# A change to a kernel

A Trainium2 kernel in raw Bass for eight cores. Each change is traced through the code before it is run; then its result is given, and at the end why.

## The inputs

From the reference program:

~~~python
kernel_name = 'mk_metaformer_d1_conv_nhwc512_r4_8652d1'
~~~

The reference program's inputs, by name, type and shape, before any split over the cores:

~~~text
x: float32 [32, 56, 56, 128]
L0_conv_w1: float32 [1, 1, 128, 64]
L0_conv_g1: float32 [64]
L0_conv_b1: float32 [64]
L0_conv_m1: float32 [64]
L0_conv_v1: float32 [64]
L0_conv_w2: float32 [3, 3, 2, 64]
L0_conv_g2: float32 [64]
L0_conv_b2: float32 [64]
L0_conv_m2: float32 [64]
L0_conv_v2: float32 [64]
L0_conv_w3: float32 [1, 1, 64, 128]
L0_conv_g3: float32 [128]
L0_conv_b3: float32 [128]
L0_conv_m3: float32 [128]
L0_conv_v3: float32 [128]
L0_ffn_Wa: float32 [3, 40, 40]
L0_ffn_ba: float32 [3, 40]
L0_ffn_Ws: float32 [3, 40, 40]
L0_ffn_bs: float32 [3, 40]
~~~

## The kernel

This version passes the check below. Parts that the changes do not touch are left out, as marked.

~~~python
from contextlib import ExitStack
import numpy as np
import concourse.bass as bass
from concourse import mybir
F32 = mybir.dt.float32
BF16 = mybir.dt.bfloat16
ALU = mybir.AluOpType
ACT = mybir.ActivationFunctionType
AX_X = mybir.AxisListType.X
P = 128
CORES = 8
BATCH_ALL, HEIGHT, WIDTH, C = 32, 56, 56, 128
BATCH = BATCH_ALL // CORES
CM = 64
HALF = CM // 2
PAIRS = BATCH // 2
NJ, NQ = 7, 8
NPAIR = (NJ + 1) // 2
NK, NO = 4, 2
RING = HEIGHT // (NK * NO)
GROUPS = PAIRS * RING
NT = NJ * P
NH = NT // NO
WPAD = 2
WROW = NJ * NQ * 2
WSLOT = WPAD + WROW
WLEN = RING * NK * WSLOT + 2 * WPAD
WIN_ROWS = (1, 2, 0, 3)
GE = 40
UNITS = 3
U0 = GE + 1
U1 = GE + 2
FW = 32
FB = UNITS * FW
NB = 3
NOUT = 6
H1_COL = (0, 3 * P, 2 * P)
YROWS = 32
YSTEP = 11
NIBBLE = 16
BN_EPS = 0.001
LN1_EPS, LN2_EPS = 1e-6, 1e-5
ROUND = float(2 ** 23)
BIG = float(2 ** 100)
F_NIB, F_HI, F_MID, F_LO, F_ONE, F_OFF = 0, 9, 15, 19, 21, 24
BEHIND = 5
ACT_TILES, ACT_FIRST, FIRST = 3, 2, 5
LAST_FREE = 3
FIRST_TILES = 4
WARM = 8
KEEP_WARM = 5
STEPS = GROUPS + 12
FILLED, FEATURED, DRAINS, LAST_ROWS, LAST_CONV = 6, 9, 14, 17, 19
N_VAR = 1
N_LN = N_VAR + 4
N_RS = 3
N_FEAT = 17
F_READ = 5
N_PICK = 2
N_POST = 8
K_ID, K_W16, K_IOTA, K_EPS, K_NHALF, K_PART = 0, 128, 176, 192, 206, 207
K_END = K_PART + 3
E_BN = K_END
E_W1 = E_BN + 4 * 4
EARLY = E_W1 + CM
# ... lines 66 to 70 left out
LATE = L_L2 + (2 * NB - 1) * YROWS
def build(nc, x, early, late, out):
    ctx = ExitStack()
    with ctx:
        def sb(name, shape, dt=F32):
            return ctx.enter_context(nc.sbuf_tensor(name, shape, dt))
        def sem(name):
            return ctx.enter_context(nc.semaphore(name))
# ... lines 79 to 85 left out
        l0_raw = late_sb[0:FB, L_L0:L_L1]
        l1_sb = late_sb[0:UNITS * U0, L_L1:L_L2].rearrange("p (s n) -> p s n", s=2)
        l2_sb = late_sb[0:UNITS * U1, L_L2:LATE].rearrange("p (b n) -> p b n", n=YROWS)
        warm = sb("warm", [P, 1])
        bn_scale = sb("bn_scale", [P, 4])
# ... lines 91 to 130 left out
        ft_sb = sb("ft_sb", [FB, 2, NB * P], BF16)
        h0_sb = sb("h0_sb", [UNITS * U0, 3, 4 * P])
        h1_sb = sb("h1_sb", [UNITS * U1, 5 * P])
        yt_sb = sb("yt_sb", [NB * YROWS, P])
        both = sb("both", [P, 2, NJ, 3, 2])
        ysel = sb("ysel", [P, 2, NJ, 3])
# ... lines 137 to 141 left out
        pt = ctx.enter_context(nc.psum_tensor("pt", [P, 1024], F32))
        p3 = ctx.enter_context(nc.psum_tensor("p3", [P, 1024], F32))
        p1 = ctx.enter_context(nc.psum_tensor("p1", [P, 512], F32))
        p2 = ctx.enter_context(nc.psum_tensor("p2", [P, 512], F32))
        ph0 = ctx.enter_context(nc.psum_tensor("ph0", [P, 512], F32))
        pm = ctx.enter_context(nc.psum_tensor("pm", [P, 512], F32))
        pyt = p1[0:NB * YROWS, 0:P]
        py = pt[:, NT:NT + NB * YROWS]
        early_loaded = sem("early_loaded")
        late_loaded = sem("late_loaded")
# ... lines 152 to 171 left out
        h2_ready = sem("h2_ready")
        c3_psum = sem("c3_psum")
        x1_steps = sem("x1_steps")
        feat_steps = sem("feat_steps")
        ft_psum = sem("ft_psum")
        ft_ready = sem("ft_ready")
        h0_psum = sem("h0_psum")
        h0_ready = sem("h0_ready")
        h1_psum = sem("h1_psum")
        h1_ready = sem("h1_ready")
        yt_psum = sem("yt_psum")
        yt_ready = sem("yt_ready")
        y_psum = sem("y_psum")
        base_ready = sem("base_ready")
        z_act_ready = sem("z_act_ready")
        pick_steps = sem("pick_steps")
        post_steps = [sem(f"post_steps{n}") for n in range(2)]
        BN3_DIAG = 3
        CONV3_SETUP = BN3_DIAG + 1 + 2 * NO
        N_SETUP = CONV3_SETUP + 9 + UNITS + 2
        N_BN = 5
        N_CLEARED = 7
        BN_SCALE1, BN_SCALE2, BN_SCALE3 = 0, 2, 3
        def at(g, count, stage, *part):
            if 0 <= g < count:
                stage(g, *part)
        def act_tiles(g):
            return ACT_FIRST if 1 <= g < FIRST else ACT_TILES
        def feature_rows(g):
            return (p2 if g >= GROUPS - LAST_FREE else ph0)[0:FB, 0:NB * P // 2].bitcast(BF16)
        def layer0_bank(g, c):
            if c == 2 and g == GROUPS - 1:
                return p3[:, 0:512]
            return p3[:, 512:1024] if c == 1 and g >= GROUPS - LAST_FREE else ph0
        def layer1_rows(c):
            bank, first, n = ((p1, 0, 2 * P), (pm, 2 * P, 2 * P), (pm, P, P))[c]
            return bank[0:UNITS * U1, first:first + n]
        with nc.Block() as block:
            @block.sync
            def _(sp):
                def load(g):
                    pair, v = divmod(g, RING)
                    if g >= RING:
                        sp.wait_ge(x1_steps, 2 * (g - RING + 1))
                    if g == 0:
                        sp.dma_start(x_sb[:, v, 0:FIRST_TILES].rearrange("p j c -> p (j c)"), x[g, :, 0:C * FIRST_TILES]).then_inc(x_begun, 16)
                        sp.dma_start(x_sb[:, v, FIRST_TILES:NJ].rearrange("p j c -> p (j c)"), x[g, :, C * FIRST_TILES:NT]).then_inc(x_loaded[v], 16)
                        return
                    if g == 1:
                        sp.wait_ge(x_begun, 16)
                    elif g < 5:
                        sp.wait_ge(x_loaded[g - 2], 16)
                    if g == 4:
                        sp.dma_start(late_sb[:], late).then_inc(late_loaded, 16)
                    sp.dma_start(x_sb[:, v].rearrange("p j c -> p (j c)"), x[g]).then_inc(x_loaded[v], 16)
                def copy_rows(g):
                    pair, v = divmod(g, RING)
                    sp.wait_ge(win_ready, 2 * g + 2)
                    k = NK * v
                    n = NK - 1 if v == RING - 1 else NK
                    sp.dma_start(win[CM:CM + HALF, :, WSLOT * (k + 1):WSLOT * (k + 1 + n)],
                                 win[HALF:CM, :, WSLOT * k:WSLOT * (k + n)]).then_inc(rows_copied[v], 16)
                    n = 1 if v == 0 else 0
                    sp.dma_start(win[CM + HALF:P, :, WSLOT * (k - 1 + n):WSLOT * (k + NK - 1)],
                                 win[0:HALF, :, WSLOT * (k + n):WSLOT * (k + NK)]).then_inc(rows_copied[v], 16)
                def store(g):
                    pair, v = divmod(g, RING)
                    sp.wait_ge(post_steps[g % 2], N_POST * (g // 2 + 1))
                    sp.dma_start(out[g], o_sb[:, v].rearrange("p j c -> p (j c)")).then_inc(out_stored[v], 16)
                for step in range(STEPS):
                    if step < FILLED:
                        at(step, GROUPS, load)
                        at(step - 4, GROUPS, copy_rows)
                    elif step < DRAINS:
                        at(step - 4, GROUPS, copy_rows)
                        at(step, GROUPS, load)
                        at(step - 11, GROUPS, store)
                    else:
                        at(step - 4, GROUPS, copy_rows)
                        at(step - 11, GROUPS, store)
                for v in range(RING):
                    sp.wait_ge(out_stored[v], 16 * PAIRS)
            @block.tensor
            def _(pe):
                def warm_up(_):
                    for n in range(WARM):
                        nc.tensor.matmul(pm[:].rearrange("p (n c) -> p n c", c=P), ones[:], ones[:, None, :].to_broadcast([P, 4, P]),
                                         start=True, stop=True)
                def keep_warm(_):
                    nc.tensor.matmul(pm[:, 0:2 * P].rearrange("p (n c) -> p n c", c=P), ones[:], ones[:, None, :].to_broadcast([P, 2, P]),
                                     start=True, stop=True)
                pe.wait_ge(rings_cleared, 1)
                warm_up(0)
                pe.wait_ge(early_loaded, 16)
                def spread_conv3(_):
                    pe.wait_ge(setup_steps, BN3_DIAG)
                    nc.tensor.matmul(p3[:, 0:2 * C], ones[:], diag[:], start=True, stop=True).then_inc(bn3_psum, 1)
                def transpose(g):
                    v = g % RING
                    pe.wait_ge(z_ready, g + 1)
                    pe.wait_ge(z_act_ready, g + 1)
                    if g >= 1:
                        pe.wait_ge(zt_ready, g)
                    shown = g - 8
                    if shown >= 0:
                        pe.wait_ge(pick_steps, N_PICK * shown + 1)
                    for j in range(NJ):
                        last = nc.tensor.transpose(pt[:, P * j:P * j + P], z_sb[:, v, j], ident)
                    last.then_inc(zt_psum, 1)
                def conv1(g):
# ... lines 282 to 285 left out
                    if g >= 6:
                        pe.wait_ge(h1_ready, 2 * (g - 6) + 1)
                    shown = min(g - 7, GROUPS - 1)
                    if shown >= 0:
                        pe.wait_ge(yt_ready, shown + 1)
                    for h in range(2):
                        for o in range(NO):
                            b = NO * h + o
                            last = nc.tensor.matmul(p1[32 * b:32 * b + 32, 0:NH].rearrange("p (j a) -> p j a", j=NJ),
                                                    w1_sb[:, HALF * h:HALF * h + HALF], zt_sb[:, v, :, 64 * o:64 * o + 64],
                                                    start=True, stop=True)
                    last.then_inc(c1_psum, 1)
                def conv2(g, dx):
                    pair, v = divmod(g, RING)
                    if dx == 0:
# ... lines 301 to 307 left out
                        if g >= 1:
                            pe.wait_ge(h2_ready, 2 * g)
                    first = WSLOT * NK * v + WPAD + 2 * dx
                    for h in range(2):
                        rows = win[:, h, first:first + NK * WSLOT].rearrange("p (k a) -> p k a", a=WSLOT)[:, :, 0:WROW]
                        for o in range(NO):
                            b = NO * o + h
                            last = nc.tensor.matmul(p2[32 * b:32 * b + 32, 0:NH].rearrange("p (k a) -> p k a", k=NK),
                                                    v2_sb[:, h, dx + 1, HALF * o:HALF * o + HALF], rows,
                                                    start=(dx == 0), stop=(dx == -1))
                    if dx == -1:
                        last.then_inc(c2_psum, 1)
                def conv3(g):
                    v = g % RING
                    pe.wait_ge(h2_ready, 2 * (g + 1))
                    if g == 0:
                        pe.wait_ge(setup_steps, CONV3_SETUP)
                    if g >= 1:
                        pe.wait_ge(x1_steps, 2 * g - 1)
                    for j in range(NJ):
                        for o in range(NO):
                            last = nc.tensor.matmul(p3[CM * o:CM * o + CM, P * j:P * j + P], h2_sb[:, j, o], w3_sb[:, o],
                                                    start=True, stop=True)
                    last.then_inc(c3_psum, 1)
                def features(g):
                    v = g % RING
                    pe.wait_ge(feat_steps, N_FEAT * (g + 1))
                    if g == 0:
                        pe.wait_ge(setup_steps, N_SETUP)
                    if g >= GROUPS - LAST_FREE:
                        pe.wait_ge(h2_ready, 2 * GROUPS)
                        pe.wait_ge(ft_ready, g)
                    elif g >= 1:
                        pe.wait_ge(h0_ready, 3 * g)
                    for b in range(NB):
                        last = nc.tensor.transpose(feature_rows(g)[:, P * b:P * b + P], feat[:, v, FB * b:FB * b + FB], ident_bf[:])
                    last.then_inc(ft_psum, 1)
                def cols(c):
                    return (0, 2 * P) if c < 2 else (2 * P, P)
                def layer0(g, c):
                    v = g % RING
                    if c == 0:
                        pe.wait_ge(ft_ready, g + 1)
                    if c > 0 and g >= GROUPS - LAST_FREE:
                        if c == 1 or g == GROUPS - 1:
                            pe.wait_ge(x1_steps, 2 * GROUPS - 1)
                        else:
                            pe.wait_ge(h0_ready, 3 * g + 1)
                    elif c > 0 or g >= 1:
                        pe.wait_ge(h0_ready, 3 * g + c)
                    lo, n = cols(c)
                    for p in range(2):
                        last = nc.tensor.matmul(layer0_bank(g, c)[0:UNITS * U0, n * p:n * p + n], l0_sb[:, c, p], ft_sb[:, g % 2, lo:lo + n],
                                                start=True, stop=True)
                    last.then_inc(h0_psum, 1)
                def layer1(g, c):
                    if c == 0 and g >= 1:
                        pe.wait_ge(yt_ready, g)
                    if c == 1 and g >= 1:
                        pe.wait_ge(h1_ready, 2 * g)
                    pe.wait_ge(h0_ready, 3 * g + c + 1)
                    lo, n = cols(c)
                    for p in range(2):
                        last = nc.tensor.matmul(layer1_rows(c), l1_sb[:, p], h0_sb[:, c, n * p:n * p + n],
                                                start=(p == 0), stop=(p == 1))
                    last.then_inc(h1_psum, 1)
                def layer2(g):
                    v = g % RING
                    pe.wait_ge(h1_ready, 2 * g + 2)
                    if g >= 1:
                        pe.wait_ge(yt_ready, g)
                    newest = min(g + 6, GROUPS - 1)
                    if newest >= 0:
                        pe.wait_ge(win_ready, 2 * (newest + 1))
                    for c, b in ((0, 0), (0, 1), (2, 2), (1, 0), (1, 1)):
                        w = l2_sb[:, 2 * b + (c if b < 2 else 0)]
                        last = nc.tensor.matmul(pyt[YROWS * b:YROWS * (b + 1)], w, h1_sb[:, H1_COL[c] + P * (b % 2):H1_COL[c] + P * (b % 2) + P],
                                                start=(c != 1), stop=(c != 0), skip_group_check=True)
                    last.then_inc(yt_psum, 1)
                def outputs(g):
                    v = g % RING
                    pe.wait_ge(yt_ready, g + 1)
                    if g >= 1:
                        pe.wait_ge(pick_steps, N_PICK * (g - 1) + 1)
                    t = min(g + 7, GROUPS - 1)
                    if t >= 0:
                        pe.wait_ge(zt_ready, t + 1)
                    nc.tensor.transpose(py, yt_sb[:], ident[0:NB * YROWS, 0:NB * YROWS]).then_inc(y_psum, 1)
                for step in range(STEPS):
                    if step < FILLED:
                        at(step - 2, GROUPS, transpose)
                        at(step - 5, GROUPS, conv2, 0)
                        at(step - 5, GROUPS, conv2, 1)
                        at(step - 3, 1, spread_conv3)
                        at(step - 5, GROUPS, conv2, -1)
                        at(step - 2, KEEP_WARM, keep_warm)
                        at(step - 2, GROUPS, conv1)
                        at(step - 2, KEEP_WARM - 2, keep_warm)
                        at(step - 5, GROUPS, conv3)
                    elif step < LAST_ROWS:
                        at(step - 8, GROUPS, features)
# ... lines 409 to 412 left out
                        at(step - 5, GROUPS, conv2, -1)
                        at(step - 9, GROUPS, layer2)
                        at(step - 2, GROUPS, transpose)
                        at(step - 2, KEEP_WARM, keep_warm)
# ... lines 417 to 419 left out
                        at(step - 8, GROUPS, layer0, 1)
                        at(step - 8, GROUPS, layer1, 0)
                        at(step - 8, GROUPS, layer0, 2)
                        at(step - 8, GROUPS, layer1, 1)
                        if step < LAST_ROWS - 1:
                            at(step - 8, GROUPS, layer1, 2)
                    elif step < LAST_CONV:
                        at(step - 8, GROUPS, features)
                        at(step - 5, GROUPS, conv2, 0)
                        at(step - 5, GROUPS, conv2, 1)
                        at(step - 5, GROUPS, conv2, -1)
                        at(step - 9, GROUPS, layer1, 2)
                        at(step - 8, GROUPS, layer0, 0)
                        at(step - 5, GROUPS, conv3)
                        at(step - 9, GROUPS, layer2)
                        at(step - 8, GROUPS, layer0, 1)
                        at(step - 8, GROUPS, layer1, 0)
                        at(step - 9, GROUPS, outputs)
                        at(step - 8, GROUPS, layer0, 2)
                        at(step - 8, GROUPS, layer1, 1)
                    elif step == LAST_CONV:
                        at(step - 8, GROUPS, features)
                        at(step - 9, GROUPS, layer1, 2)
                        at(step - 8, GROUPS, layer0, 0)
                        at(step - 8, GROUPS, layer0, 1)
                        at(step - 9, GROUPS, layer2)
                        at(step - 8, GROUPS, layer1, 0)
                        at(step - 9, GROUPS, outputs)
                        at(step - 8, GROUPS, layer0, 2)
                        at(step - 7, GROUPS, features)
                        at(step - 8, GROUPS, layer1, 1)
                    elif step == LAST_CONV + 1:
                        at(step - 8, GROUPS, layer0, 0)
                        at(step - 8, GROUPS, layer0, 1)
                        at(step - 9, GROUPS, layer1, 2)
                        at(step - 9, GROUPS, layer2)
                        at(step - 8, GROUPS, layer1, 0)
                        at(step - 8, GROUPS, layer0, 2)
                        at(step - 9, GROUPS, outputs)
                        at(step - 8, GROUPS, layer1, 1)
                    elif step == LAST_CONV + 2:
                        at(step - 8, GROUPS, features)
                        at(step - 9, GROUPS, layer1, 2)
                        at(step - 8, GROUPS, layer0, 0)
                        at(step - 8, GROUPS, layer0, 1)
                        at(step - 8, GROUPS, layer0, 2)
                        at(step - 9, GROUPS, layer2)
                        at(step - 8, GROUPS, layer1, 0)
                        at(step - 9, GROUPS, outputs)
                        at(step - 8, GROUPS, layer1, 1)
                    elif step == LAST_CONV + 3:
                        at(step - 9, GROUPS, layer1, 2)
                        at(step - 9, GROUPS, layer2)
                        at(step - 9, GROUPS, outputs)
            @block.scalar
            def _(act):
                act.dma_start(early_sb[:], early).then_inc(early_loaded, 16)
                act.wait_ge(warm_ready, 1)
                nc.scalar.activation(warm[:], warm[:], ACT.Sqrt)
                def zt_out(g):
                    v = g % RING
                    act.wait_ge(zt_psum, g + 1)
                    if g >= RING:
                        act.wait_ge(c1_psum, g - RING + 1)
                    nc.scalar.copy(zt_sb[:, v].rearrange("p j t -> p (j t)"), pt[:, 0:NT]).then_inc(zt_ready, 1)
                def win_out(g, h):
                    v = g % RING
                    if h == 0:
                        act.wait_ge(c1_psum, g + 1)
                        if g == 0:
                            act.wait_ge(bn_folded, N_BN)
                            act.wait_ge(rings_cleared, N_CLEARED)
                        if g >= RING - 1:
                            act.wait_ge(c2_psum, g - RING + 2)
                    block = slice(CM * h, CM * h + CM)
                    dst = win[0:CM, h, WSLOT * NK * v:WSLOT * NK * (v + 1)].rearrange("p (k a) -> p k a", a=WSLOT)[:, :, WPAD:]
                    nc.scalar.activation(dst, p1[block, 0:NH].rearrange("p (a k) -> p k a", k=NK), ACT.Relu,
                                         scale=bn_scale[block, BN_SCALE1 + h:BN_SCALE1 + h + 1],
                                         bias=bn_bias[block, BN_SCALE1 + h:BN_SCALE1 + h + 1]).then_inc(win_ready, 1)
                def h2_out(g):
                    v = g % RING
                    act.wait_ge(c2_psum, g + 1)
                    if g >= 1:
                        act.wait_ge(c3_psum, g)
                    for o in range(NO):
                        rows = slice(CM * o, CM * o + CM)
                        nc.scalar.activation(h2_sb[rows, :, o].rearrange("p j (a k) -> p j a k", k=NK),
                                             p2[rows, 0:NH].rearrange("p (k j a) -> p j a k", k=NK, j=NJ), ACT.Relu,
                                             scale=bn_scale[rows, BN_SCALE2:BN_SCALE2 + 1],
                                             bias=bn_bias[rows, BN_SCALE2:BN_SCALE2 + 1]).then_inc(h2_ready, 1)
                def normalise_act(g, part):
                    v = g % RING
                    if part == 0:
                        act.wait_ge(rs_steps, N_RS * (g + 1))
                        if g >= RING:
                            act.wait_ge(x1_steps, 2 * (g - RING + 1))
                    for j in range(act_tiles(g) - 1) if part == 0 else range(act_tiles(g) - 1, act_tiles(g)):
                        last = nc.scalar.activation(z_sb[:, v, j], x_sb[:, v, j], ACT.Identity,
                                                    scale=rs_sb[:, v, 0, j:j + 1], bias=rs_sb[:, v, 1, j:j + 1])
                    if part == 1:
                        last.then_inc(z_act_ready, 1)
                def ft_out(g):
                    v = g % RING
                    act.wait_ge(ft_psum, g + 1)
                    if g >= 2:
                        act.wait_ge(h0_psum, 3 * (g - 1))
                    nc.scalar.copy(ft_sb[:, g % 2], feature_rows(g)).then_inc(ft_ready, 1)
                def h0_out(g, c):
                    v = g % RING
                    n = 4 * P if c < 2 else 2 * P
                    act.wait_ge(h0_psum, 3 * g + c + 1)
                    if g >= 1:
                        act.wait_ge(h1_psum, 3 * (g - 1) + c + 1)
                    nc.scalar.activation(h0_sb[:, c, 0:n], layer0_bank(g, c)[0:UNITS * U0, 0:n], ACT.Relu).then_inc(h0_ready, 1)
                def h1_out(g, part):
                    bank, first, lo, n = ((p1, 0, 0, 2 * P), (pm, P, 2 * P, 3 * P))[part]
                    act.wait_ge(h1_psum, 3 * g + (1, 3)[part])
                    if g >= 1:
                        act.wait_ge(yt_psum, g)
                    nc.scalar.activation(h1_sb[:, lo:lo + n], bank[0:UNITS * U1, first:first + n], ACT.Relu).then_inc(h1_ready, 1)
                def yt_out(g):
                    v = g % RING
                    act.wait_ge(yt_psum, g + 1)
                    if g >= 1:
                        act.wait_ge(y_psum, g)
                    nc.scalar.copy(yt_sb[:], pyt).then_inc(yt_ready, 1)
                def roots(n):
                    w = n % RING
                    act.wait_ge(ln_steps, N_LN * n + N_VAR)
                    nc.scalar.activation(std[:], veps[:, w], ACT.Sqrt).then_inc(std_ready, 1)
                for step in range(STEPS):
                    if step < FILLED:
                        at(step - 2, GROUPS, normalise_act, 0)
                        at(step - 2, GROUPS, normalise_act, 1)
                        if step < FILLED - 1:
                            at(step - 1, GROUPS + BEHIND, roots)
                        at(step - 3, GROUPS, win_out, 0)
                        at(step - 3, GROUPS, win_out, 1)
                        at(step - 2, GROUPS, zt_out)
                        if step == FILLED - 1:
                            at(step - 1, GROUPS + BEHIND, roots)
                        at(step - 5, GROUPS, h2_out)
                    elif step < LAST_ROWS:
                        if step == FILLED:
                            at(step - 2, GROUPS, normalise_act, 0)
                        at(step - 8, GROUPS, ft_out)
                        at(step - 3, GROUPS, win_out, 0)
                        at(step - 3, GROUPS, win_out, 1)
                        at(step - 2, GROUPS, normalise_act, 1)
                        at(step - 5, GROUPS, h2_out)
                        at(step - 8, GROUPS, h0_out, 0)
                        at(step - 1, GROUPS + BEHIND, roots)
                        at(step - 2, GROUPS, zt_out)
                        at(step - 9, GROUPS, yt_out)
                        at(step - 8, GROUPS, h0_out, 1)
                        at(step - 8, GROUPS, h1_out, 0)
                        at(step - 8, GROUPS, h0_out, 2)
                        at(step - 1, GROUPS, normalise_act, 0)
                        if step < LAST_ROWS - 1:
                            at(step - 8, GROUPS, h1_out, 1)
                    elif step < LAST_CONV:
                        at(step - 8, GROUPS, ft_out)
                        at(step - 5, GROUPS, h2_out)
                        at(step - 9, GROUPS, h1_out, 1)
                        at(step - 8, GROUPS, h0_out, 0)
                        at(step - 1, GROUPS + BEHIND, roots)
                        at(step - 9, GROUPS, yt_out)
                        at(step - 8, GROUPS, h0_out, 1)
                        at(step - 8, GROUPS, h1_out, 0)
                        at(step - 8, GROUPS, h0_out, 2)
                    elif step == LAST_CONV:
                        at(step - 8, GROUPS, ft_out)
                        at(step - 9, GROUPS, h1_out, 1)
                        at(step - 8, GROUPS, h0_out, 0)
                        at(step - 8, GROUPS, h0_out, 1)
                        at(step - 9, GROUPS, yt_out)
                        at(step - 8, GROUPS, h1_out, 0)
                        at(step - 8, GROUPS, h0_out, 2)
                        at(step - 7, GROUPS, ft_out)
                    elif step == LAST_CONV + 1:
                        at(step - 2, GROUPS + BEHIND, roots)
                        at(step - 8, GROUPS, h0_out, 0)
                        at(step - 9, GROUPS, h1_out, 1)
                        at(step - 8, GROUPS, h0_out, 1)
                        at(step - 9, GROUPS, yt_out)
                        at(step - 8, GROUPS, h1_out, 0)
                        at(step - 8, GROUPS, h0_out, 2)
                    elif step == LAST_CONV + 2:
                        at(step - 8, GROUPS, ft_out)
                        at(step - 9, GROUPS, h1_out, 1)
                        at(step - 8, GROUPS, h0_out, 0)
                        at(step - 8, GROUPS, h0_out, 1)
                        at(step - 9, GROUPS, yt_out)
                        at(step - 8, GROUPS, h0_out, 2)
                        at(step - 8, GROUPS, h1_out, 0)
                    elif step == LAST_CONV + 3:
                        at(step - 9, GROUPS, h1_out, 1)
                        at(step - 9, GROUPS, yt_out)
            @block.gpsimd
            def _(pool):
                nc.gpsimd.memset(ones[:], 1.0).then_inc(rings_cleared, 1)
                pads = win[:, :, WSLOT:-WSLOT - 2 * WPAD].rearrange("p h (k a) -> p h k a", a=WSLOT)[:, :, :, 0:WPAD]
                nc.gpsimd.memset(pads, 0.0).then_inc(rings_cleared, 1)
                nc.gpsimd.memset(win[:, :, 0:WSLOT], 0.0).then_inc(rings_cleared, 1)
                nc.gpsimd.memset(win[:, :, -WSLOT - 2 * WPAD:], 0.0).then_inc(rings_cleared, 1)
                nc.gpsimd.memset(feat[:], 0.0).then_inc(rings_cleared, 1)
                nc.gpsimd.memset(h2_sb[:], 0.0).then_inc(rings_cleared, 1)
                nc.gpsimd.memset(l0_sb[:], 0.0).then_inc(rings_cleared, 1)
                pool.wait_ge(early_loaded, 16)
                gain, shift, mean, var = (bn_sb[:, n] for n in range(4))
                nc.gpsimd.tensor_scalar(bn_tmp[:], var, 1.0, BN_EPS, ALU.mult, ALU.add).then_inc(bn_folded, 1)
                pool.wait_ge(bn_folded, 1)
                nc.gpsimd.tensor_tensor(bn_bias[:], bn_tmp[:], neg_half.to_broadcast([P, 4]), ALU.pow).then_inc(bn_folded, 1)
                pool.wait_ge(bn_folded, 2)
                nc.gpsimd.tensor_tensor(bn_scale[:], bn_bias[:], gain, ALU.mult).then_inc(bn_folded, 1)
                pool.wait_ge(bn_folded, 3)
                nc.gpsimd.tensor_tensor(bn_tmp[:], bn_scale[:], mean, ALU.mult).then_inc(bn_folded, 1)
                pool.wait_ge(bn_folded, 4)
                nc.gpsimd.tensor_tensor(bn_bias[:], shift, bn_tmp[:], ALU.subtract).then_inc(bn_folded, 1)
                def scales(n):
                    w = n % RING
                    pool.wait_ge(ln_steps, N_LN * (n + 1))
                    nc.gpsimd.tensor_scalar(rs_sb[:, w, 3].rearrange("p (n j) -> p n j", n=2), stats[:, w, :, 0:NJ, 1], -1.0, 1.0,
                                            ALU.mult, ALU.mult).then_inc(rs_steps, 1)
                    nc.gpsimd.tensor_scalar(rs_sb[:, w, 2], rs_sb[:, w, 0], 1.0, 1.0, ALU.mult, ALU.add).then_inc(rs_steps, 1)
                    pool.wait_ge(rs_steps, N_RS * n + 1)
                    nc.gpsimd.tensor_tensor(rs_sb[:, w, 1], rs_sb[:, w, 0], rs_sb[:, w, 3], ALU.mult).then_inc(rs_steps, 1)
                def base_pool(g, part):
                    v = g % RING
                    w = (v + BEHIND) % RING
                    if part == 0:
                        pool.wait_ge(rs_steps, N_RS * (g + BEHIND + 1))
                        pool.wait_ge(feat_steps, N_FEAT * g + F_READ)
                    half = NJ // 2
                    for j in range(half) if part == 0 else range(half, NJ):
                        last = nc.gpsimd.tensor_scalar(o_sb[:, v, j], o_sb[:, v, j], rs_sb[:, w, 2, NJ + j:NJ + j + 1],
                                                       rs_sb[:, w, 1, NJ + j:NJ + j + 1], ALU.mult, ALU.add)
                    if part == 1:
                        last.then_inc(base_ready, 1)
                def normalise(g):
                    v = g % RING
                    pool.wait_ge(rs_steps, N_RS * (g + 1))
                    if g >= RING:
                        pool.wait_ge(x1_steps, 2 * (g - RING + 1))
                    pool.nop(nofuse=True)
                    for j in range(act_tiles(g), NJ):
                        last = nc.gpsimd.tensor_scalar(z_sb[:, v, j], x_sb[:, v, j], rs_sb[:, v, 0, j:j + 1],
                                                       rs_sb[:, v, 1, j:j + 1], ALU.mult, ALU.add)
                    last.then_inc(z_ready, 1)
                for step in range(STEPS):
# ... lines 670 to 677 left out
                    elif step == DRAINS:
# ... lines 679 to 681 left out
                        at(step - 7, GROUPS, base_pool, 1)
                    else:
                        at(step, GROUPS + BEHIND, scales)
                        if step < DRAINS + 3:
                            for part in range(2):
                                base_pool(2 * step - 22, part)
                            for part in range(2):
                                base_pool(2 * step - 21, part)
                        else:
                            at(step - 5, GROUPS, base_pool, 0)
                            at(step - 5, GROUPS, base_pool, 1)
            @block.vector
            def _(dve):
# ... lines 695 to 697 left out
                def fold_conv3(_):
                    dve.wait_ge(bn_folded, N_BN)
                    nc.vector.tensor_scalar(diag[:, 0:C], ident, bn_scale[:, BN_SCALE3:BN_SCALE3 + 1], None, ALU.mult).then_inc(setup_steps, 1)
                    nc.vector.tensor_scalar(diag[:, C:2 * C], ident, bn_bias[:, BN_SCALE3:BN_SCALE3 + 1], None, ALU.mult).then_inc(setup_steps, 1)
                def split_conv3(_):
                    k = BN3_DIAG
                    dve.wait_ge(late_loaded, 16)
                    dve.wait_ge(rings_cleared, N_CLEARED)
                    dve.wait_ge(bn3_psum, 1)
                    nc.vector.tensor_tensor(w3_sb[:], w3_raw[:, None, :].to_broadcast([P, NO, C]),
                                            p3[:, None, 0:C].to_broadcast([P, NO, C]), ALU.mult).then_inc(setup_steps, 1)
                    dve.wait_ge(setup_steps, k + 1)
                    for o in range(NO):
                        row = CM * (1 - o)
                        nc.vector.tensor_copy(w3_sb[row:row + 1, o], p3[row:row + 1, C:2 * C]).then_inc(setup_steps, 1)
                        nc.vector.memset(h2_sb[row:row + 1, :, o], 1.0).then_inc(setup_steps, 1)
                def split_layer0(_):
# ... lines 715 to 737 left out
                    to += [(0, l0_sb[0:FW, 2, :, U0 * a:U0 * a + U0], 2 * a, 2) for a in range(2)]
                    for row, dst, first, n in to:
                        rows, cols = slice(row, row + FW), slice(U0 * first, U0 * (first + n))
                        nc.vector.scalar_tensor_tensor(dst, part[rows, 2, cols].rearrange("p (s n) -> p s n", n=U0), pick[2][rows],
                                                       wide[rows, cols].rearrange("p (s n) -> p s n", n=U0),
                                                       ALU.mult, ALU.add).then_inc(setup_steps, 1)
                def pair_of(tiles, i):
                    if 2 * i + 1 < NJ:
                        return tiles[:, 2 * i:2 * i + 2].rearrange("p t c -> p c t")
                    return tiles[:, 2 * i, :, None].to_broadcast([P, C, 2])
                def stats1(g, i):
                    pair, v = divmod(g, RING)
                    if g == 0 and i == 0:
                        dve.wait_ge(x_begun, 16)
                    if i == (FIRST_TILES // 2 if g == 0 else 0):
                        dve.wait_ge(x_loaded[v], 16 * (pair + 1))
                    last = nc.vector.bn_stats(stats[:, v, 0, 2 * i:2 * i + 2].rearrange("p t s -> p (t s)"), pair_of(x_sb[:, v], i))
                    if i == NPAIR - 1:
                        last.then_inc(stats1_taken, 1)
                def stats2(g, i):
                    v = g % RING
                    if i == 0:
                        dve.wait_ge(x1_steps, 2 * (g + 1))
                    last = nc.vector.bn_stats(stats[:, (v + BEHIND) % RING, 1, 2 * i:2 * i + 2].rearrange("p t s -> p (t s)"),
                                              pair_of(o_sb[:, v], i))
                    if i == NPAIR - 1:
                        last.then_inc(stats2_taken, 1)
                def moments(n):
                    w = n % RING
                    if n == 0:
                        dve.wait_ge(early_loaded, 16)
                    dve.wait_ge(stats1_taken, min(n, GROUPS - 1) + 1)
                    if n >= BEHIND:
                        dve.wait_ge(stats2_taken, n - BEHIND + 1)
                    if n >= RING:
                        dve.wait_ge(z_ready, n - RING + 1)
                        dve.wait_ge(z_act_ready, n - RING + 1)
                    nc.vector.scalar_tensor_tensor(veps[:, w].rearrange("p (n j) -> p n j", n=2), stats[:, w, :, 0:NJ, 2], 1.0 / C,
                                                   eps.rearrange("p (n j) -> p n j", n=2), ALU.mult, ALU.add).then_inc(ln_steps, 1)
                def inverse(n, part):
# ... lines 778 to 785 left out
                    elif part == 2:
                        dve.wait_ge(ln_steps, k + 2)
                        nc.vector.tensor_tensor(near_one[:], half_sq[:], veps[:, w], ALU.mult).then_inc(ln_steps, 1)
                    else:
                        dve.wait_ge(ln_steps, k + 3)
                        old = n - RING - BEHIND
# ... lines 792 to 794 left out
                def residual(g, part):
                    pair, v = divmod(g, RING)
                    z = z_sb[:, v].rearrange("p j c -> p (j c)")
                    if part == 0:
                        dve.wait_ge(c3_psum, g + 1)
                        nc.vector.tensor_tensor(z, p3[:, 0:NT], z, ALU.add).then_inc(x1_steps, 1)
                    else:
                        dve.wait_ge(x1_steps, 2 * g + 1)
                        if g >= RING:
                            dve.wait_ge(out_stored[v], 16 * pair)
                        nc.vector.scalar_tensor_tensor(o_sb[:, v].rearrange("p j c -> p (j c)"), z, 0.0, x_sb[:, v].rearrange("p j c -> p (j c)"),
                                                       ALU.max, ALU.add).then_inc(x1_steps, 1)
                def features(g, part):
# ... lines 808 to 812 left out
                    def spread(ap, n):
                        return ap[:, :, :, None].to_broadcast([P, NJ, ap.shape[2], n])
                    def each(ap, n):
                        return ap[:, :, None].to_broadcast([P, NJ, n])
# ... lines 817 to 851 left out
                    elif part == 5:
# ... lines 853 to 857 left out
                        nc.vector.tensor_tensor(m[:, :, 1], notadd[:], flags[:, :, 2], ALU.mult).then_inc(feat_steps, 1)
                    else:
                        dve.wait_ge(feat_steps, k + 13)
                        nc.vector.scalar_tensor_tensor(f[:, :, F_NIB:F_HI].rearrange("p t (a n) -> p t a n", n=3), spread(best[:], 3), float(NIBBLE),
# ... lines 862 to 864 left out
                def post(g, part):
# ... lines 866 to 892 left out
                    elif part in (6, 7):
                        n, lo = ((0, 32), (1, 36))[part - 6]
                        dve.wait_ge(done, k + part - 1)
                        if part == 6:
                            dve.wait_ge(base_ready, g + 1)
                        o = o_sb[:, v, :, lo:lo + NIBBLE]
                        nc.vector.scalar_tensor_tensor(o, hot[:, g % 2, :, n], 2.0, o, ALU.mult, ALU.add).then_inc(done, 1)
                    else:
                        dve.wait_ge(done, k + 7)
                        o = o_sb[:, v, :, 40]
                        nc.vector.scalar_tensor_tensor(o, yclip[:, g % 2, :, 2], 0.5, o, ALU.is_gt, ALU.add).then_inc(done, 1)
                for step in range(STEPS):
# ... lines 905 to 915 left out
                    elif step < FEATURED:
# ... lines 917 to 925 left out
                        at(step - 2, GROUPS, stats1, 1)
                        at(step - 3, GROUPS + BEHIND if step > FILLED else 0, inverse, 1)
                        at(step - 12, GROUPS, post, 7)
                        at(step - 3, GROUPS + BEHIND if step > FILLED else 0, inverse, 2)
                        at(step - 9, GROUPS, features, 3)
                        at(step - 3, GROUPS + BEHIND if step > FILLED else 0, inverse, 3)
                        at(step - 12, GROUPS, post, 8)
                        at(step - 9, GROUPS, features, 4)
# ... lines 934 to 1041 left out
                    elif step == LAST_CONV + 3:
# ... lines 1043 to 1052 left out
                        at(step - 11, GROUPS, post, 8)
                    else:
                        at(step - 11, GROUPS, post, 0)
                        at(step - 11, GROUPS, post, 1)
# ... lines 1057 to 1063 left out
def _constants():
    k = np.zeros((P, K_END), np.float32)
    k[:, K_ID:K_ID + P] = np.eye(P)
    k[:, K_W16:K_W16 + 48] = np.tile(np.arange(-16, 0), 3)
    k[:, K_IOTA:K_IOTA + 16] = np.arange(1, 17)
    k[:, K_EPS:K_EPS + NJ] = LN1_EPS
    k[:, K_EPS + NJ:K_EPS + 2 * NJ] = LN2_EPS
    k[:, K_NHALF] = -0.5
    for row, part in _feature_parts():
        for t in range(UNITS):
            k[FW * t + row, K_PART + part] = 1.0
    return k
def _feature_parts():
    rows = [(F_NIB + 3 * a + n, n) for a in range(3) for n in range(3)]
    rows += [(F_HI + 3 * a + n, n) for a in range(2) for n in range(3)]
    rows += [(F_MID + 2 * a + n, n) for a in range(2) for n in range(2)]
    rows += [(F_LO + a, 0) for a in range(2)]
    rows += [(F_ONE + n, n) for n in range(3)]
    rows += [(F_OFF + a, 0) for a in range(2)]
    return rows
def _layer0(W, b):
    out = np.zeros((2, 2, FW, U0), np.float32)
    for pos in range(2):
        for p in range(2):
            o = out[pos, p]
            nib = (0, 2) if pos == 0 else (1, 0)
            for n in range(3):
                o[F_NIB + 3 * nib[0] + n, :GE] = W[p][0][:, 0]
# ... lines 1092 to 1101 left out
def _place(inputs):
# ... lines 1103 to 1105 left out
    for n, part in enumerate("gbmv"):
        p1, p2, p3 = f[part + "1"], f[part + "2"], f[part + "3"]
        bn[:, n, 0] = np.tile(p1[:HALF], 4)
        bn[:, n, 1] = np.tile(p1[HALF:], 4)
        bn[:, n, 2] = np.tile(p2, 2)
# ... lines 1111 to 1119 left out
    l0 = np.tile(_layer0(W, bias).transpose(2, 0, 1, 3), (UNITS, 1, 1, 1))
    l1 = np.zeros((UNITS, U0, 2, UNITS, U1), np.float32)
    l2 = np.zeros((UNITS, U1, 2 * NB - 1, YROWS), np.float32)
    for p in range(2):
        for t in range(UNITS):
# ... lines 1125 to 1127 left out
        def head(t, m, row, which):
            l2[t, :GE, m, row] = W[p][2][which]
            l2[t, GE + p, m, row] = bias[p][2][which]
        last = GE - 1
        for j in range(NJ):
            b, t = divmod(j, UNITS)
            row = YSTEP * j - YROWS * b + p
            if b < NB - 1:
                head(t, 2 * b, row, 25)
                head(t, 2 * b + 1, row + 2, 25)
                head(t, 2 * b + 1, row + 4, last)
            else:
                head(0, 2 * b, row, 25)
                head(1, 2 * b, row + 2, 25)
                head(1, 2 * b, row + 4, last)
    early = np.zeros((P, EARLY), np.float32)
    late = np.zeros((P, LATE), np.float32)
    for first, part in ((0, _constants()), (E_BN, bn), (E_W1, f["w1"].reshape(C, CM))):
        early[:, first:first + part.size // P] = part.reshape(P, -1)
    w3 = np.tile(f["w3"].reshape(CM, C), (NO, 1))
    for first, rows, part in ((L_V2, P, v2), (L_W3, P, w3), (L_L0, FB, l0), (L_L1, UNITS * U0, l1), (L_L2, UNITS * U1, l2)):
        late[:rows, first:first + part.size // rows] = part.reshape(rows, -1)
    return {"early": early, "late": late}
IMAGE_DIMS = (PAIRS, 2, RING, NK, NO, NJ, NQ, C)
GROUP_ORDER = (0, 2, 4, 6, 1, 3, 5, 7)
def _to_groups(images):
    return np.ascontiguousarray(images.reshape(IMAGE_DIMS).transpose(GROUP_ORDER)).reshape(GROUPS, P, NT)
def _from_groups(groups):
    dims = [IMAGE_DIMS[d] for d in GROUP_ORDER]
    return groups.reshape(dims).transpose(np.argsort(GROUP_ORDER)).reshape(BATCH, HEIGHT, WIDTH, C)
def kernel(**inputs):
    import concourse.bacc as bacc
    from concourse.bass_utils import run_bass_kernel_spmd as run
    nc = bacc.Bacc("TRN2", target_bir_lowering=False, num_devices=CORES)
    weights = {f"{n}_dram": a for n, a in _place({n: a for n, a in inputs.items() if n != "x"}).items()}
    x = np.asarray(inputs["x"]).reshape(CORES, BATCH, HEIGHT, WIDTH, C)
    per_core = [{"x_dram": _to_groups(x[core]), **weights} for core in range(CORES)]
    args = [nc.dram_tensor(n, a.shape, mybir.dt.from_np(a.dtype), kind="ExternalInput").ap() for n, a in per_core[0].items()]
    args.append(nc.dram_tensor("out_dram", (GROUPS, P, NT), F32, kind="ExternalOutput").ap())
    build(nc, *args)
    results = run(nc, per_core, core_ids=list(range(CORES))).results
    return np.concatenate([_from_groups(r["out_dram"]) for r in results], axis=0)
~~~

## The check

Each version is built for the chip and then run in the instruction-level simulator with its race detector on. The run must end, and the outputs must be finite and agree with the reference within bounds. A version can fail by a data race, a semaphore race, a deadlock, NaN or inf, wrong values, a read of memory that it has not written, or a refusal by the build. The simulator fills memory that was never written with NaN and refuses most reads of bytes that still belong to an earlier tile.

## Change 1, to the kernel above

~~~diff
--- before.py
+++ after.py
@@ -203,8 +203,9 @@
             if c == 2 and g == GROUPS - 1:
                 return p3[:, 0:512]
             return p3[:, 512:1024] if c == 1 and g >= GROUPS - LAST_FREE else ph0
-        def layer1_rows(c):
-            bank, first, n = ((p1, 0, 2 * P), (pm, 2 * P, 2 * P), (pm, P, P))[c]
+        def layer1_rows(g, c):
+            first_bank = (p2, 2 * P, 2 * P) if g == GROUPS - 1 else (p1, 0, 2 * P)
+            bank, first, n = (first_bank, (pm, 2 * P, 2 * P), (pm, P, P))[c]
             return bank[0:UNITS * U1, first:first + n]
         with nc.Block() as block:
             @block.sync
@@ -361,16 +362,29 @@
                                                 start=True, stop=True)
                     last.then_inc(h0_psum, 1)
                 def layer1(g, c):
-                    if c == 0 and g >= 1:
+                    if c == 0 and 1 <= g < GROUPS - 1:
                         pe.wait_ge(yt_ready, g)
-                    if c == 1 and g >= 1:
+                    if c == (2 if g == GROUPS - 1 else 1) and g >= 1:
                         pe.wait_ge(h1_ready, 2 * g)
                     pe.wait_ge(h0_ready, 3 * g + c + 1)
                     lo, n = cols(c)
                     for p in range(2):
-                        last = nc.tensor.matmul(layer1_rows(c), l1_sb[:, p], h0_sb[:, c, n * p:n * p + n],
+                        last = nc.tensor.matmul(layer1_rows(g, c), l1_sb[:, p], h0_sb[:, c, n * p:n * p + n],
                                                 start=(p == 0), stop=(p == 1))
                     last.then_inc(h1_psum, 1)
+                def layer2_last(c):
+                    g = GROUPS - 1
+                    if c == 0:
+                        pe.wait_ge(h1_ready, 2 * g + 2)
+                        pe.wait_ge(yt_ready, g)
+                    else:
+                        pe.wait_ge(h1_ready, 2 * g + 3)
+                    for n, b in ((0, 0), (0, 1), (2, 2)) if c == 0 else ((1, 0), (1, 1)):
+                        w = l2_sb[:, 2 * b + (n if b < 2 else 0)]
+                        last = nc.tensor.matmul(pyt[YROWS * b:YROWS * (b + 1)], w, h1_sb[:, H1_COL[n] + P * (b % 2):H1_COL[n] + P * (b % 2) + P],
+                                                start=(n != 1), stop=(n != 0), skip_group_check=True)
+                    if c == 1:
+                        last.then_inc(yt_psum, 1)
                 def layer2(g):
                     v = g % RING
                     pe.wait_ge(h1_ready, 2 * g + 2)
@@ -466,10 +480,11 @@
                         at(step - 9, GROUPS, layer2)
                         at(step - 8, GROUPS, layer1, 0)
                         at(step - 9, GROUPS, outputs)
+                        at(step - 8, GROUPS, layer1, 2)
                         at(step - 8, GROUPS, layer1, 1)
                     elif step == LAST_CONV + 3:
-                        at(step - 9, GROUPS, layer1, 2)
-                        at(step - 9, GROUPS, layer2)
+                        layer2_last(0)
+                        layer2_last(1)
                         at(step - 9, GROUPS, outputs)
             @block.scalar
             def _(act):
@@ -532,8 +547,12 @@
                         act.wait_ge(h1_psum, 3 * (g - 1) + c + 1)
                     nc.scalar.activation(h0_sb[:, c, 0:n], layer0_bank(g, c)[0:UNITS * U0, 0:n], ACT.Relu).then_inc(h0_ready, 1)
                 def h1_out(g, part):
-                    bank, first, lo, n = ((p1, 0, 0, 2 * P), (pm, P, 2 * P, 3 * P))[part]
-                    act.wait_ge(h1_psum, 3 * g + (1, 3)[part])
+                    if g == GROUPS - 1:
+                        bank, first, lo, n = ((p2, 2 * P, 0, 2 * P), (pm, P, 2 * P, P), (pm, 2 * P, 3 * P, 2 * P))[part]
+                        act.wait_ge(h1_psum, 3 * g + part + 1)
+                    else:
+                        bank, first, lo, n = ((p1, 0, 0, 2 * P), (pm, P, 2 * P, 3 * P))[part]
+                        act.wait_ge(h1_psum, 3 * g + (1, 3)[part])
                     if g >= 1:
                         act.wait_ge(yt_psum, g)
                     nc.scalar.activation(h1_sb[:, lo:lo + n], bank[0:UNITS * U1, first:first + n], ACT.Relu).then_inc(h1_ready, 1)
@@ -580,9 +599,9 @@
                     elif step < LAST_CONV:
                         at(step - 8, GROUPS, ft_out)
                         at(step - 5, GROUPS, h2_out)
+                        at(step - 1, GROUPS + BEHIND, roots)
                         at(step - 9, GROUPS, h1_out, 1)
                         at(step - 8, GROUPS, h0_out, 0)
-                        at(step - 1, GROUPS + BEHIND, roots)
                         at(step - 9, GROUPS, yt_out)
                         at(step - 8, GROUPS, h0_out, 1)
                         at(step - 8, GROUPS, h1_out, 0)
@@ -609,11 +628,12 @@
                         at(step - 9, GROUPS, h1_out, 1)
                         at(step - 8, GROUPS, h0_out, 0)
                         at(step - 8, GROUPS, h0_out, 1)
+                        at(step - 8, GROUPS, h0_out, 2)
                         at(step - 9, GROUPS, yt_out)
-                        at(step - 8, GROUPS, h0_out, 2)
                         at(step - 8, GROUPS, h1_out, 0)
+                        at(step - 8, GROUPS, h1_out, 1)
+                        at(step - 8, GROUPS, h1_out, 2)
                     elif step == LAST_CONV + 3:
-                        at(step - 9, GROUPS, h1_out, 1)
                         at(step - 9, GROUPS, yt_out)
             @block.gpsimd
             def _(pool):
~~~

### Trace

1. Hunks in order.
 - `layer1_rows(g, c)`: for g = GROUPS-1, c = 0 goes to p2 columns 256:512 instead of p1 0:256. c = 1 stays in pm 256:512 and c = 2 in pm 128:256.
 - `layer1`: the last group drops the `yt_ready` wait at c = 0 and moves the `h1_ready, 2 * g` wait from c = 1 to c = 2.
 - `layer2_last(c)`: layer2 of the last group in two halves, with waits on h1_ready and yt_ready and one yt_psum increment.
 - PE step LAST_CONV+2: layer1 part 2 is added before part 1. PE step LAST_CONV+3: the two halves replace layer1 part 2 and layer2.
 - `h1_out`: three parts for the last group, each with its own h1_psum value.
 - ACT steps 17 and 18: `roots` moves before `h1_out(…, 1)` and `h0_out(…, 0)`.
 - ACT step 21: h0_out 2 goes before yt_out, h1_out parts 1 and 2 are added; step 22 loses h1_out 1.

2. Numbers: RING = 56/8 = 7, PAIRS = 2, GROUPS = 14, LAST_CONV = 19. At step 21, `step - 8` is 13, the last group, and `step - 9` is 12. UNITS*U1 = 126 partitions, so layer1 outputs touch all four quadrants. p2 and pm are each [P, 512] F32, one 2 KiB bank.

3. Is p2 free for layer1(13, 0)? `feature_rows(13)` uses p2[0:96, 0:192], the same bank. layer1(13, 0) waits h0_ready 40, which is h0_out(13, 0). That needs layer0(13, 0), which waits `ft_ready, g + 1` = 14, so ft_out(13) has finished its read. conv2's last rows left p2 before that, by `pe.wait_ge(h2_ready, 2 * GROUPS)` in features. The access is ordered, and columns 256:512 fit the bank.

4. Does dropping `yt_ready` at c = 0 expose p1? layer1(13, 0) no longer writes p1; yt_out(12) reads p1 while PE writes p2, a different bank. layer2_last(0), which does write p1, waits `yt_ready, g` = 13. Closed.

5. Counts of h1_psum. Groups 0 to 12 give 39. For group 13 the PE order is c = 0 (40), c = 2 (41), c = 1 (42). h1_out parts wait 40, 41, 42 and read p2 256:512, pm 128:256, pm 256:512 into h1_sb at 0, 256, 384. H1_COL = (0, 384, 256) matches. The Trainium skill's TensorE page says matmuls complete in program order, so each value names its group of matmuls.

6. h1_ready: 26 after group 12, then 27, 28, 29. layer2_last(0) uses c = 0 and c = 2 and waits 28; layer2_last(1) uses c = 1 and waits 29. Both match. Accumulation: b = 0, 1, 2 sit on separate quadrants of p1, each opened with start at n = 0 or 2, and n = 1 adds afterwards with start false. Same arithmetic as layer2. Block 2 has its single matmul with stop true, since n = 2.

7. Deadlock at step 21? PE: layer0(13, 0..2), layer2(12), layer1(13, 0), outputs(12), layer1(13, 2), layer1(13, 1). ACT: h0_out(13, 0..2), yt_out(12), h1_out(13, 0..2). h0_out(13, 2) waits h0_psum 42 and h1_psum 39, both issued on PE before layer2(12). yt_out(12) waits yt_psum 13 from layer2(12), which itself needs h1_ready 26, done earlier on ACT by h1_out(12, 1). outputs(12) needs yt_ready 13. No cycle. h1_sb reuse: `act.wait_ge(yt_psum, g)` = 13 covers layer2(12).

8. Does the earlier `roots` close a cycle at step 17? roots(16) waits ln_steps from moments(16), hence stats2(11), residual(11) and c3_psum 12. conv3(11) belongs to PE step 16 and needs h2_ready 24, issued on ACT in step 16. The moved-past h1_out(8, 1) feeds layer2(8) and yt_out(8), and yt_out(8) already stood behind roots. h0_out(9, 0) feeds only layer1 and later layer0. conv3(12) stands before layer2(8) on PE and waits neither. Step 18 has the same shape. Some DVE order is left out, but nothing printed that DVE reads comes from what roots newly overtakes before yt_out.

9. Bank pm in the last group. PE runs layer1(13, 2) into pm[0:126, 128:256]; its guard is `c == (2 if g == GROUPS - 1 else 1)`, h1_ready 26, so h1_out(12, 1) has finished with pm. Next on PE comes layer1(13, 1) into pm[0:126, 256:512]. Which waits hold it? Only `pe.wait_ge(h0_ready, 3 * g + c + 1)` = 41, already met since layer1(13, 2) waited 42. So it starts directly behind.

10. On ACT, h1_out(13, 1) waits `h1_psum, 3 * g + part + 1` = 41, reached when layer1(13, 2) completes, and reads pm[0:126, 128:256]. Does anything order this read against layer1(13, 1)? The read does not wait 42; the matmuls do not wait h1_ready 28. yt_psum 13 and yt_ready 13 are older events. Nothing does. The columns are disjoint (128:256 against 256:512), yet the bank and quadrants are the same. The Trainium skill's PSUM page says a TensorE write and a ScalarE read of one bank × quadrant at once collide even at disjoint columns, and that the guard must be by bank. Before the change, the pm read waited 3g + 3, after all pm writes of the group.

11. Can timing hide it? h1_out(13, 0), started from 40, copies 256 columns while PE does outputs(12) and layer1(13, 2). Then the pm read becomes ready just as the two 256-column matmuls of layer1(13, 1) stream. Overlap is likely, and in any case no edge exists. The kernel guards by bank elsewhere: outputs writes pt columns 896:992, outside the 0:896 that zt_out reads, and still waits `zt_ready, t + 1`.

12. Remaining places: h1_out(13, 2) waits 42, after all pm writes. h1_out(13, 0) reads p2 while PE writes pt and pm. yt_out(13) waits yt_psum 14, set by layer2_last(1). These are ordered.

13. Weighing: operands, counts and waits for progress hold, so the run should end, and the values would be right if banks did not collide. The one fault is the unordered pair on bank pm in group 13, layer1(13, 1) writing against h1_out(13, 1) reading. The forecast is a data race reported as a PSUM bank conflict.

Verdict before the run: it fails with a data race (chance of passing: 8 in 100).

### Result

The version failed with a data race.

~~~text
PsumBankConflict: PSUM bank conflict (core 0): Activation READ(pm) and the earlier PE WRITE(pm) both use PSUM bank 7, partitions 0-31, and nothing orders them: the earlier instruction is PE instruction #823 and engine Activation is only synchronized with PE instructions through #821.
Prior Instruction I-1371 :  PE Matmult out=[dt.float32@pm_set+256:[[512, 126], [1, 256]]] in=[dt.float32@h0_sb_set+768:[[1536, 123], [1, 256]], dt.float32@late_sb_set+802:[[1088, 123], [1, 126]]] start_tensor_calc=False stop_tensor_calc=True tile_size=(128, 128) tile_position=(0, 0)  update:S[h1_psum]++1
Current Instruction I-1910 : ACT Activation wait:S[yt_psum]>=13 out=[dt.float32@h1_sb_set+256:[[640, 126], [1, 128]]] in=[dt.float32@pm_set+128:[[512, 126], [1, 128]], 0, 1, 0] func=ActivationFunctionType.Relu  update:S[h1_ready]++1
~~~

## Trying a fix

Step 10 found this: PE #823 is the second matmul of layer1(13, 1) into `pm_set+256`; Activation, reading `pm_set+128` in h1_out(13, 1), is synchronized only through #821. Part 2 needs another bank; p1 is free once outputs(12) has waited for `yt_ready` 13, keeping the early copy.

~~~diff
--- before.py
+++ after.py
@@ -206,5 +206,6 @@
         def layer1_rows(g, c):
             first_bank = (p2, 2 * P, 2 * P) if g == GROUPS - 1 else (p1, 0, 2 * P)
-            bank, first, n = (first_bank, (pm, 2 * P, 2 * P), (pm, P, P))[c]
+            last_bank = (p1, 0, P) if g == GROUPS - 1 else (pm, P, P)
+            bank, first, n = (first_bank, (pm, 2 * P, 2 * P), last_bank)[c]
             return bank[0:UNITS * U1, first:first + n]
         with nc.Block() as block:
@@ -549,5 +550,5 @@
                 def h1_out(g, part):
                     if g == GROUPS - 1:
-                        bank, first, lo, n = ((p2, 2 * P, 0, 2 * P), (pm, P, 2 * P, P), (pm, 2 * P, 3 * P, 2 * P))[part]
+                        bank, first, lo, n = ((p2, 2 * P, 0, 2 * P), (p1, 0, 2 * P, P), (pm, 2 * P, 3 * P, 2 * P))[part]
                         act.wait_ge(h1_psum, 3 * g + part + 1)
                     else:
~~~

h1_out(13, 1) now reads p1 while layer1(13, 1) writes pm. The new write to p1 follows yt_out(12) through outputs(12), and layer2_last(0) waits for `h1_ready` 28 before overwriting p1. All counts, operands and h1_sb columns stay. The `h1_ready` 26 wait still precedes the pm write. The remaining risk is a later fault in the split layer2 or in the closing steps that this conflict hid; none is visible. Chance of passing: 92 in 100.

The patched version passed the check.

The run confirms that part 2's move to p1 removes the reported conflict and that the split `layer2_last` passes the check; the patched version was not run on a chip. The patch cures the fault. It keeps the early part-1 read and adds no wait. It gives up part 2's place in pm: `layer2_last(0)` now overwrites the bank that h1_out(13, 1) reads, already ordered by its `h1_ready` wait. Making h1_out(13, 1) wait for 42 would also mend it, at the cost of the early read.

## Why change 1 failed

The rule that decides is on the Trainium skill's PSUM page: two engines must be ordered per bank × quadrant, disjoint columns included.

Before the change, one read of pm took all three blocks of columns after the group's last layer1 matmul, so no pm write of the group was still to come.

A chip would be harmed whenever the accesses overlap: by that page the error is raised and a colliding read mostly gets wrong data. No chip run shows whether the two overlap.

The trace in hindsight. Step 10 decided it, with step 9 showing that nothing holds the pm write back.

Step 8 is false where it says h0_out(9, 0) "feeds only layer1 and later layer0". features(10) also waits, through `pe.wait_ge(h0_ready, 3 * g)`, for 30, a count that includes it. Its no-cycle conclusion also leaned on left-out DVE order.

Step 11's "Overlap is likely" was a timing guess; the message shows only the missing order. The patched version keeps the lines behind the deadlock and p2 doubts, and it passed. The trace named no second fault, and none showed.

To carry over. When a PSUM read that waited for all of a group's matmuls is split so that parts start earlier, check that every matmul still to write the bank × quadrants that a part reads is ordered after that part's read; disjoint columns in one bank do not separate the engines.
